# A change to a kernel

A Trainium2 kernel in raw Bass. Each change is traced through the code before it is run; then its result is given, and at the end why.

## The inputs

From the reference program:

~~~python
kernel_name = 'mk_flamingo_gated_d2_seqx_r8_54fc59'
~~~

The reference program's inputs, by name, type and shape:

~~~text
x: float32 [8, 128, 256]
fside_S2_0: float32 [128]
ctx_2048: float32 [8, 128, 256]
mask_Bx1x2048_fk1: float32 [8, 1, 256]
g_xattn: float32 [2]
g_ffn: float32 [2]
L0_xattn_k: float32 [16, 256]
L0_ffn_kernel: float32 [256, 256]
L0_ffn_bias: float32 [256]
L1_xattn_Wq: float32 [128, 128]
L1_xattn_bq: float32 [128]
L1_xattn_Wk: float32 [128, 128]
L1_xattn_bk: float32 [128]
L1_xattn_Wv: float32 [128, 128]
L1_xattn_bv: float32 [128]
L1_ffn_gate_w: float32 [8, 256]
L1_ffn_w_gate: float32 [8, 256, 176]
L1_ffn_w_up: float32 [8, 256, 176]
L1_ffn_w_down: float32 [8, 176, 256]
L1_ffn_sw_gate: float32 [256, 704]
L1_ffn_sw_up: float32 [256, 704]
L1_ffn_sw_down: float32 [704, 256]
L1_ffn_shared_gate_w: float32 [256, 1]
~~~

## The kernel

This version passes the check below. Parts that the changes do not touch are left out, as marked.

~~~python
import concourse.bass as bass
from concourse import mybir
from contextlib import ExitStack
B, TOK, L = 8, 128, 256
NH0, HD0 = 16, 8
NH1, HD1 = 16, 8
NE, EI, SI = 8, 176, 704
NI = NE * EI + SI
NCH = -(-NI // 128)
WCOLS = 2 * 128 + 2 * 128 + L + 128
NEG = 1000000.0
QMAX = 127.0
ROUND = 12582912.0
EPS = 1e-05
NO = 2 * B
BD = 6
RQ = 32
def flamingo_program(nc, x, ctx, ctxT, mask, maskT, kpad, skip, gains, kern, biasq, wqkvT, bqk, bv,
                     routerT, wpack, ident_d, heads_d, earlier_d, out):
    f32, f32r, bf16 = mybir.dt.float32, mybir.dt.float32r, mybir.dt.bfloat16
    ALU, ACT, AX = mybir.AluOpType, mybir.ActivationFunctionType, mybir.AxisListType
    ds = bass.ds
    stack = ExitStack()
    with stack:
        def sb(name, shape, dt=f32):
            return stack.enter_context(nc.sbuf_tensor(name, shape, dt))
        def sem(name):
            return stack.enter_context(nc.semaphore(name))
        X = sb("X", [128, B, L])
        C = sb("C", [128, B, L])
        XN = sb("XN", [128, B, L])
        CT = sb("CT", [128, 2, B, TOK])
        VT = sb("VT", [128, 2, B, TOK])
        OT = sb("OT", [128, 2, B, TOK])
        CG = sb("CG", [128, B, L])
        T = sb("T", [128, 4, L])
        KVP = sb("KVP", [128, 4, 1024])
# ... lines 38 to 59 left out
        MB = sb("MB", [128, B, L])
        msk = sb("msk", [B, L])
        HI = sb("HI", [128, B, L], f32r)
        LO = sb("LO", [128, B, L], f32r)
        VA = sb("VA", [128, 2 * B, 128])
        QS = [sb(f"QS{j}", [128, 4, 2, L], f32r) for j in range(4)]
        KS = [sb(f"KS{j}", [128, 4, 2, L], f32r) for j in range(4)]
        Q2 = sb("Q2", [128, 2, 2, L], f32r)
        NM = sb("NM", [128, 2, 2, 2, 128], f32r)
# ... lines 69 to 72 left out
        FX = [sb(f"FX{r}", [128, 2 * L]) for r in range(2)]
# ... lines 74 to 76 left out
        def row(t):
            return t.rearrange("p h l -> p (h l)")
        def flat(t):
            return t.rearrange("p a b l -> p (a b l)")
# ... lines 81 to 83 left out
        OV = [T[:, 2 * r:2 * r + 2, :].rearrange("p s l -> p (s l)") for r in range(2)]
        qb = T[:, :, :].rearrange("p j l -> p (j l)").bitcast(bf16).rearrange("p (b l) -> p b l", b=B)
        qbT = osb[:, 0, :, :].rearrange("p j l -> p (j l)").bitcast(bf16).rearrange("p (k b t) -> p k b t", k=2, b=B)
        def token_group(t, n):
            return t[:, :, 4 * n:4 * n + 4, :]
        CR = VA[:, :, :].rearrange("p (k b) t -> p k b t", k=2)
        VZ = [flat(t[:, :, :, :])[:, 0:1024].rearrange("p (k g a c) -> p k g a c", k=2, g=4, a=4) for t in (CT, OT)]
        VD = [flat(t[:, :, :, :])[:, 1024:1536] for t in (CT, OT)]
        SWAP = [16 + c for c in range(16)] + list(range(16))
        KHI, KLO = (KVP[:, 2 * r:2 * r + 2, :].rearrange("p a n -> p (a n)").bitcast(f32r) for r in range(2))
        PRO = [KVP[:, i // 2, (i % 2) * 512:(i % 2) * 512 + 512] for i in range(8)]
        KF = VT[:, :, :, :].rearrange("p k b t -> p (k b t)")
        VF = VT[:, :, :, :].rearrange("p k b t -> p (k b t)")
        QF = row(CG[:, :, :])
        PRE = [osb[:, i // 2, 2 * (i % 2):2 * (i % 2) + 2, :].rearrange("p j l -> p (j l)") for i in range(4)]
        PRE += [QF[:, i * 512:(i + 1) * 512] for i in range(3)] + [row(XN[:, :, :])[:, 1024:1536]]
        PR = (PRE, PRO)
        AQ = row(HI[0:B, :, :]).rearrange("p (r l) -> p r l", r=8)
        AK = row(LO[0:B, :, :]).rearrange("p (r l) -> p r l", r=8)
        XT = VT
        XTH = row(HI[:, :, :]).rearrange("p (k b t) -> p k b t", k=2, b=B)
        XTL = row(LO[:, :, :]).rearrange("p (k b t) -> p k b t", k=2, b=B)
        WST = [row(C[:, :, :])[:, r * 1024:r * 1024 + WCOLS] for r in range(2)]
        SIL = [KVP[:, 2, r * 512:(r + 1) * 512] for r in range(2)]
        TU = [KVP[:, 3, r * 512:(r + 1) * 512] for r in range(2)]
        HH = [osb[:, 0, 2 * r:2 * r + 2, :].rearrange("p a l -> p (a l)") for r in range(2)]
        WHI = [flat(QS[r][:, :, :, :])[:, 0:WCOLS] for r in range(4)]
        WLO = [flat(KS[r][:, :, :, :])[:, 0:768] for r in range(4)]
        HHI = [flat(QS[r][:, :, :, :])[:, 1024:1536] for r in range(2)]
        HLO = [flat(KS[r][:, :, :, :])[:, 1024:1536] for r in range(2)]
        CBT = [flat(QS[t][:, :, :, :])[:, 1536:2048] for t in range(2)]
        ZR = flat(KS[0][:, :, :, :])[:, 1536:2048]
        R1, R2 = (QF[:, c:c + 256].rearrange("p (b i j) -> p b i j", b=B // 2, i=NE) for c in (1536, 1792))
        rt = sb("rt", [128, 2, NE + 1])
        LG = sb("LG", [128, B, NE + 1])
        EX = sb("EX", [128, B, NE])
        early = sb("early", [128, NE, NE])
        rank = sb("rank", [128, B, NE])
        CB = sb("CB", [128, B, NE + 1])
        PS = stack.enter_context(nc.psum_tensor("PS", [128, 8, 512], f32))
        def banks(a, n):
            return PS[:, a:a + n, :].rearrange("p a c -> p (a c)")
        def scratch(name, shape):
            return nc.dram_tensor(name, shape, f32, kind="Internal").ap()
# ... lines 128 to 131 left out
        names = """ctx_in cr_in ct_in consts_in kern_in attn_in msk_in mask_in router_in
# ... lines 133 to 137 left out
            side_done parts_done swap_done sums_done ready
            x3_done xt_ps xt_done xth_done xtl_done l_ps l_done l_exp cb_done
            cbt_ps cbt_done cbt_zero whi_done wlo_done
            guc_g guc_u guc_c sil_done t_done h_done hhi_done hlo_done down_half down_done y_done out_done""".split()
        S = {n: sem(n) for n in names}
# ... lines 143 to 150 left out
        def need(eng, name, n):
            if not (isinstance(n, int) and n <= 0):
                eng.wait_ge(S[name], n)
        def after(eng, ins, name, n):
            ins.then_inc(S[name], 1)
            eng.wait_ge(S[name], n)
        def head_of(a, g):
            return 4 * g + a
        def use_of_max(o):
            return 9 * o - 3 if o else 0
        def use_of_score(o, i):
            return 9 * o + 1 + i + i // 5
        def turn_bank(use):
            return (4, 5, 7)[use % 3]
        def places(o):
            return o // 4, (o // 2) % 2, 2 * (o % 2)
        def backwards(t):
            return t.rearrange("p b (k l) -> p b k l", k=2)[:, :, :, 127::-1]
        class Steps:
            def __init__(self, eng, name):
                self.eng, self.name, self.n = eng, name, 0
            def tick(self, ins):
                ins.then_inc(S[self.name], 1)
                self.n += 1
            def sync(self):
                self.eng.wait_ge(S[self.name], self.n)
            def link(self, ins):
                self.tick(ins)
                self.sync()
# ... lines 180 to 185 left out
            def load_T(i):
                for j in range(4):
                    need(sp, "y_ps", 4 * i + j - 3)
                    sp.dma_start(T[:, j, :], shifted[ds(4 * i + j, 1), :, :].rearrange("h p l -> (h p) l")).then_inc(T_in[j], 16)
# ... lines 190 to 215 left out
            def stack(dst, parts, src, j, done):
                for r in parts:
                    sp.dma_start(dst[j][r:128:4, :, :, :].bitcast(f32), src[:, 512 * j:512 * j + 512].bitcast(f32)).then_inc(done, 16)
# ... lines 219 to 229 left out
            def load_w(c, r, first=False):
                if not first:
                    sp.wait_ge(S["whi_done"], c - 1)
                    sp.wait_ge(S["wlo_done"], c - 1)
                sp.dma_start(WST[r], wpack[ds(c, 1), :, :].rearrange("c p n -> (c p) n")).then_inc(w_in[r], 16)
            def regroup(b):
                sp.wait_ge(S["ov_done"], b + 1)
                for r in range(2):
                    sp.dma_start(od_dram[b, :, r].rearrange("g t c q -> g (t c) q"), OV[b % 2][:, r * L:(r + 1) * L]).then_inc(S["od_out"], 16)
                sp.wait_ge(S["od_out"], 32 * (b + 1))
                need(sp, "rc_done", b - 1)
                for s in range(2):
                    sp.dma_start(dc[64 * s:64 * s + 64, b % 2, :],
                                 od_dram[b, :, :, 1, HD1 * s].rearrange("g r (e q) -> (g r) e q", e=8)).then_inc(dc_in[b % 2], 16)
                need(sp, "x3_done", 3 * (b - 1) + 1 if b > 1 else 0)
                sp.dma_start(VD[b % 2][:, 0:L], od_dram[b, :, :, 0].rearrange("g r c q -> (g r) c q")).then_inc(vn_in[b % 2], 16)
            def give_back(b):
                sp.wait_ge(S["rc_done"], b + 1)
                for s in range(2):
                    sp.dma_start(rd_dram[b].rearrange("(m s) (e q) -> s m e q", s=2, e=8)[s], rc[64 * s:64 * s + 64, b % 2, :]).then_inc(S["rd_out"], 16)
                sp.wait_ge(S["rd_out"], 32 * (b + 1))
                sp.dma_start(VD[b % 2][:, L:2 * L], rd_dram[b].unsqueeze(1).to_broadcast([NH1, HD1, L])).then_inc(rd_in[b % 2], 16)
# ... lines 252 to 275 left out
        def _(act):
# ... lines 277 to 309 left out
            def take_k(n):
                act.wait_ge(S["kp_ps"], n + 1)
                act.activation(KF[:, n * 512:(n + 1) * 512], PS[:, 4 + n, :], ACT.Identity, bias=bqk_sb[:, 1:2]).then_inc(S["k_t"], 1)
            def take_v(n):
                act.wait_ge(S["vp_ps"], n + 1)
                for i in range(4 * n, 4 * n + 4):
                    act.activation(VA[:, i, :], PS[:, n, (i % 4) * 128:(i % 4 + 1) * 128], ACT.Copy, scale=smt[:, i:i + 1]).then_inc(S["v_t"], 1)
            def high(n, dst, src, ready, done):
                act.wait_ge(S[ready], n + 1)
                act.activation(dst[:, n * 512:(n + 1) * 512], src[:, n * 512:(n + 1) * 512], ACT.Copy).then_inc(S[done], 1)
            def round_in(t):
                act.wait_ge(S["xs_done"], t + 1)
                for b in range(4 * t, 4 * t + 4):
                    act.activation(CG[:, b, :], XN[:, b, :], ACT.Identity, bias=rnd[:, 0:1], scale=small[:, 8, b:b + 1]).then_inc(S["xr_done"], 1)
            def turn_in(t):
                b = slice(4 * t, 4 * t + 4)
                act.wait_ge(S["xq_t"], t + 1)
                act.activation(qb[:, b, :], CG[:, b, :], ACT.Copy, bias=-ROUND).then_inc(S["xq_done"], 1)
                act.wait_ge(S["qT_ps"], t + 1)
                act.activation(qbT[:, :, b, :], PS[:, t, :].bitcast(bf16).rearrange("p (k b t) -> p k b t", k=2, b=4),
                               ACT.Copy).then_inc(S["qT_done"], 1)
            def round_out(t):
                act.wait_ge(S["ys_done"], t + 1)
                for b in range(4 * t, 4 * t + 4):
                    act.activation(CG[:, b, :], CG[:, b, :], ACT.Identity, bias=rnd[:, 0:1], scale=small[:, 12, b:b + 1]).then_inc(S["yr_done"], 1)
# ... lines 335 to 356 left out
            def exp_head(o, i):
                act.wait_ge(S["e_ps"], 8 * o + i + 1)
                if i % 4 == 0:
                    need(act, "pv_done", 2 * o - 3 + i // 4 if o > 1 else 0)
                act.activation(PR[o % 2][i], PS[:, turn_bank(use_of_score(o, i)), :], ACT.Exp).then_inc(S["p_done"], 1)
            def take_q2(o):
                act.wait_ge(S["aux_ps"], o + 1)
                need(act, "e_ps", 8 * (o - 1))
                act.activation(Q2[:, o % 2, :, :].rearrange("p a l -> p (a l)"), PS[:, turn_bank(use_of_max(o)), :], ACT.Copy).then_inc(S["q2_done"], 1)
            def take_parts(b):
                act.wait_ge(S["pv_done"], 4 * b + 4)
                need(act, "od_out", 32 * BD)
                need(act, "swap_done", b - BD)
                for e in range(2):
                    act.activation(OV[0][:, e * L:(e + 1) * L], PS[:, 6, e * L:(e + 1) * L], ACT.Copy, scale=side[:, 1 - e:2 - e]).then_inc(S["parts_done"], 1)
# ... lines 372 to 385 left out
            def router_exp(t):
                b = slice(4 * t, 4 * t + 4)
                act.wait_ge(S["l_done"], 2 * t + 2)
                act.activation(EX[:, b, :], EX[:, b, :], ACT.Exp).then_inc(S["l_exp"], 1)
                act.activation(CB[:, b, NE:NE + 1], LG[:, b, NE:NE + 1], ACT.Exp, scale=-1.0).then_inc(S["l_exp"], 1)
            router_exp(0)
            take_parts(B - 1)
            def turned_high(n, b):
                act.wait_ge(S["xt_done"], n)
                act.activation(XTH[:, :, b, :], XT[:, :, b, :], ACT.Copy).then_inc(S["xth_done"], 1)
            def split_w(i, r):
                act.wait_ge(w_in[r % 2], 16 * (2 * i + r // 2) + (64 if isinstance(i, int) and i == NCH // 4 else 16))
                if isinstance(i, int) and i == 0:
                    act.wait_ge(S["e_ps"], 8 * NO)
                    act.wait_ge(S["whi_done"], 3)
                else:
                    act.wait_ge(S["down_done"], 8 * i + r - 3)
                act.activation(WHI[r], WST[r % 2], ACT.Copy).then_inc(S["whi_done"], 1)
            def act_silu(i, m):
                n = 8 * i + m
                act.wait_ge(S["guc_g"], n + 1)
                need(act, "t_done", n - 1)
                act.activation(SIL[m % 2], PS[:, 4 + (3 * m) % 4, :], ACT.Silu).then_inc(S["sil_done"], 1)
            def act_hi(i, m):
                n = 8 * i + m
                act.wait_ge(S["h_done"], n + 1)
                need(act, "down_done", n - 1)
                act.activation(HHI[m % 2], HH[m % 2], ACT.Copy).then_inc(S["hhi_done"], 1)
            def act_chunks(i, first=False, last=False):
                for m in range(8):
                    if first and m == 0:
                        split_w(0, 3)
                    elif m < 2 and not first:
                        split_w(i, m + 2)
                    elif m == 6 or (m == 7 and not last):
                        split_w(i + 1, m - 6)
                    if not (first and m == 3):
                        act_silu(i, m)
                    if first and m == 2:
                        turned_high(2, slice(4, 7))
                    act_hi(i, m)
                    if first and m == 2:
                        act_silu(i, 3)
                        turned_high(3, slice(7, 8))
                    if first and m == 3:
                        router_exp(1)
            act_chunks(0, first=True)
# ... lines 433 to 438 left out
        def _(pool):
            def power(k, b=slice(0, B)):
                pool.wait_ge(S["var_done"], k)
                pool.tensor_tensor(rstd[:, b], ve[:, b], mhalf[:, b], ALU.pow).then_inc(S["rstd_done"], 1)
            after(pool, pool.memset(mhalf[:, :], -0.5), "const_set", 1)
            after(pool, pool.memset(rnd[:, :], ROUND), "const_set", 2)
            power(1, slice(0, 4))
            power(2, slice(4, 8))
            pool.wait_ge(S["cr_in"], 16)
            vt16 = VT[:, :, :, :].rearrange("p k b t -> p (k b) t")
            cr16 = CR.rearrange("p k b t -> p (k b) t")
            def product(h):
                need(pool, "y_ps", h - 1)
                v = vt16[:, :, h * HD0:(h + 1) * HD0].unsqueeze(2).to_broadcast([128, 2 * B, HD0, HD0])
                c = cr16[:, :, h * HD0:(h + 1) * HD0].unsqueeze(3).to_broadcast([128, 2 * B, HD0, HD0])
                o = KVP[:, h % 2, :].rearrange("p (n j i) -> p n j i", n=2 * B, j=HD0)
                if h == 0:
                    for half, done in enumerate(("kv_first", "kv_done")):
                        n = slice(half * B, half * B + B)
                        pool.wait_ge(S["vt_done"], 2 * half + 2)
                        pool.tensor_tensor(o[:, n], v[:, n], c[:, n], ALU.mult).then_inc(S[done], 1)
                else:
                    pool.tensor_tensor(o, v, c, ALU.mult).then_inc(S["kv_done"], 1)
# ... lines 462 to 471 left out
            def low(n, dst, src, hi, ready, done):
                c = slice(n * 512, (n + 1) * 512)
                pool.wait_ge(S[ready], n + 1)
                pool.tensor_tensor(dst[:, c], src[:, c], hi[:, c].bitcast(f32), ALU.subtract).then_inc(S[done], 1)
            def mask_k(n):
                c = slice(n * 512, (n + 1) * 512)
                pool.wait_ge(S["k_t"], n + 1)
                pool.tensor_tensor(KF[:, c], KF[:, c], row(MB[:, :, :])[:, c], ALU.mult).then_inc(S["k_done"], 1)
            def clear_values():
                for r in range(2):
                    pool.memset(VZ[r].rearrange("p k g a c -> p (k g a c)"), 0.0).then_inc(S["vz_zero"], 1)
                pool.wait_ge(S["vz_zero"], 2)
                for r in range(2):
                    for s in range(2):
                        half = VZ[r].rearrange("p k g (e s) c -> p (k g e) s c", s=2)
                        pool.memset(half[:, :, s, 16 + HD1 * s:16 + HD1 * s + HD1], 1.0).then_inc(S["vz_zero"], 1)
            def spread_v(b):
                need(pool, "pv_done", 4 * b - 4)
                for s in range(2):
                    dst = VZ[b % 2].rearrange("p k g (e s) c -> p (k g e) s c", s=2)[:, :, s, HD1 * s:HD1 * s + HD1]
                    src = VA[:, 2 * b:2 * b + 2, :].rearrange("p k (m s d) -> p (k m) s d", s=2, d=HD1)[:, :, s, :]
                    pool.tensor_copy(dst, src).then_inc(S["vz_done"], 1)
            pool.wait_ge(S["mask_in"], 32)
            for n in range(4):
                mask_k(n)
            power(3, slice(0, 4))
            pool.wait_ge(S["ot_part"], NH0)
            pool.wait_ge(S["xn_done"], B + 4)
            for n in range(3):
                low(n, KLO, KF, KHI, "k_hi", "k_lo")
            power(4, slice(4, 8))
            pool.wait_ge(S["xn_done"], 2 * B)
            low(3, KLO, KF, KHI, "k_hi", "k_lo")
# ... lines 505 to 508 left out
            spread_v(1)
            power(5, slice(0, 4))
            pool.wait_ge(S["aux_out"], 32)
            for n in range(2):
                low(n, row(LO[:, :, :]), QF, row(HI[:, :, :]), "q_hi", "q_lo")
            power(6, slice(4, 8))
            for n in range(2, 4):
                low(n, row(LO[:, :, :]), QF, row(HI[:, :, :]), "q_hi", "q_lo")
            def negate_max(o):
                pool.wait_ge(S["s_used"], 4 * o + 4)
                need(pool, "aux_ps", o - 1)
                src = negm[:, o % 2, :, :, :]
                rows = NM[:, o % 2, :, :, :].rearrange("p a h (g r) -> p a g h r", r=32)
                after(pool, pool.tensor_copy(rows[:, :, :, :, 19], src), "nm_done", 2 * o + 1)
                pool.tensor_tensor(rows[:, :, :, :, 23], src, rows[:, :, :, :, 19].bitcast(f32), ALU.subtract).then_inc(S["nm_done"], 1)
            def add_attention(b):
                r = b % 2
                if b < BD:
                    pool.wait_ge(vn_in[r], 16 * (b // 2) + 16)
                    pool.wait_ge(rd_in[r], 16 * (b // 2) + 16)
                else:
                    pool.wait_ge(S["ov_done"], b + 1)
                    pool.wait_ge(S["ready"], b - BD + 1)
                d = VD[r] if b < BD else FX[r]
                n = d[:, 0:L]
                after(pool, pool.tensor_tensor(n, n, d[:, L:2 * L], ALU.mult), "x3_done", 3 * b + 2)
                after(pool, pool.tensor_tensor(n, n, MB[:, b, :], ALU.mult), "x3_done", 3 * b + 3)
                pool.tensor_tensor(X[:, b, :], X[:, b, :], n, ALU.add).then_inc(S["x3_done"], 1)
            negate_max(0)
            negate_max(1)
            pool.wait_ge(S["x3_done"], 1)
            def split_low(c, r):
                pool.wait_ge(S["whi_done"], c + 1)
                pool.tensor_tensor(WLO[r], WST[r % 2][:, 0:768], WHI[r][:, 0:768].bitcast(f32), ALU.subtract).then_inc(S["wlo_done"], 1)
            def split_ahead(c):
                pool.wait_ge(S["e_ps"], 32 * (c + 1))
                pool.wait_ge(w_in[c % 2], 16 * (c // 2) + 16)
                pool.tensor_copy(WHI[c], WST[c % 2]).then_inc(S["whi_done"], 1)
                split_low(c, c)
            def clear(*tiles):
                for t in tiles:
                    pool.memset(t.bitcast(f32), 0.0).then_inc(S["cbt_zero"], 1)
            def normalise(k, bs):
                pool.wait_ge(S["rstd_done"], k)
                for b in bs:
                    pool.tensor_scalar(XN[:, b, :], X[:, b, :], mv[:, b, 0:1], rstd[:, b:b + 1], ALU.subtract, ALU.mult).then_inc(S["xn_done"], 1)
            for o in range(NO - 2):
                negate_max(o + 2)
                if o % 2 == 0 and o > 0:
                    spread_v(o // 2 + 1)
                if o % 2 == 1 and o > 4:
                    add_attention((o - 5) // 2)
                if o == 4:
                    pool.wait_ge(S["e_ps"], 32)
                    clear(CBT[0], ZR)
                if o == 6:
                    split_ahead(0)
                if o == 8:
                    power(7, slice(0, 2))
                    normalise(7, range(2))
                if o == 10:
                    split_ahead(1)
                    clear(CBT[1])
                if o == 12:
                    split_ahead(2)
            power(8, slice(2, 4))
            add_attention(B - 3)
            add_attention(B - 2)
            power(9, slice(4, 7))
            pool.wait_ge(S["pv_done"], 2 * NO - 2)
            normalise(9, range(4, 7))
            add_attention(B - 1)
            split_low(3, 3)
            power(10, slice(7, 8))
            normalise(10, range(7, 8))
            for n, b in enumerate((slice(4, 7), slice(7, 8))):
                pool.wait_ge(S["xth_done"], n + 2)
                pool.tensor_tensor(XTL[:, :, b, :], XT[:, :, b, :], XTH[:, :, b, :].bitcast(f32), ALU.subtract).then_inc(S["xtl_done"], 1)
            with pool.Fori(1, NCH // 4) as i:
                for r in range(4):
                    split_low(4 * i + r, r)
            split_low(NCH - 1, 0)
        @block.vector
        def _(dve):
            st = Steps(dve, "dstep")
            link, tick = st.link, st.tick
            def statistics(bs):
                for b in bs:
                    tick(dve.bn_stats(bst[:, b, :], X[:, b, :]))
            def variance(bs):
                st.sync()
                for b in bs:
                    tick(dve.bn_aggr(mv[:, b, :], bst[:, b, :]))
                st.sync()
                b = slice(bs[0], bs[-1] + 1)
                dve.tensor_scalar(ve[:, b], mv[:, b, 1], EPS, None, ALU.add).then_inc(S["var_done"], 1)
            def normalise(k, bs, mirror=False):
                dve.wait_ge(S["rstd_done"], k)
                for b in bs:
                    xb, o = X[:, b:b + 1, :], XN[:, b:b + 1, :]
                    if mirror:
                        xb, o = backwards(xb), o.rearrange("p b (k l) -> p b k l", k=2)
                    dve.tensor_scalar(o, xb, mv[:, b, 0:1], rstd[:, b:b + 1], ALU.subtract, ALU.mult).then_inc(S["xn_done"], 1)
            def scale_of(amax, scale, inv, zero, done=None):
                link(dve.tensor_scalar(zero, amax, 0.0, None, ALU.is_equal))
                link(dve.scalar_tensor_tensor(out=scale, in0=amax, scalar=1.0 / QMAX, in1=zero, op0=ALU.mult, op1=ALU.add))
                if done:
                    after(dve, dve.reciprocal(inv, scale), *done)
                else:
                    link(dve.reciprocal(inv, scale))
            link(dve.memset(ones[:, :], 1.0))
            for t in range(2):
                dve.wait_ge(x_in[t], 16)
                statistics(range(4 * t, 4 * t + 4))
                variance(range(4 * t, 4 * t + 4))
            for t in range(2):
                normalise(t + 1, range(4 * t, 4 * t + 4), mirror=True)
# ... lines 626 to 641 left out
            def quantise_bias():
                dve.wait_ge(S["bias_in"], 16)
                link(dve.tensor_reduce(small[:, 2, 0:1], bqb[:, :], AX.X, ALU.max, apply_absolute_value=True))
                scale_of(small[:, 2, 0:1], small[:, 3, 0:1], small[:, 4, 0:1], small[:, 5, 0:1])
                link(dve.tensor_scalar(bqb[:, :], bqb[:, :], small[:, 4, 0:1], ROUND, ALU.mult, ALU.add))
                link(dve.tensor_scalar(bqb[:, :], bqb[:, :], ROUND - QMAX, ROUND + QMAX, ALU.max, ALU.min))
                link(dve.tensor_scalar(bqb[:, :], bqb[:, :], ROUND, small[:, 3, 0:1], ALU.subtract, ALU.mult))
# ... lines 649 to 651 left out
            def gate_rows(i, heads_of=range(4)):
                for j in heads_of:
                    h, r = 4 * i + j, j % 2
                    dve.wait_ge(S["y_ps"], h + 1)
                    need(dve, "ot_part", h - 1)
                    c = ct16[:, :, ds(h * HD0, HD0)].unsqueeze(2).to_broadcast([128, 2 * B, HD0, HD0])
                    y = banks(2 * r, 2).rearrange("p (n j i) -> p n j i", n=2 * B, j=HD0)
                    yx = KVP[:, 2 + r, :].rearrange("p (n j i) -> p n j i", n=2 * B, j=HD0)
                    after(dve, dve.tensor_tensor(yx, y, c, ALU.mult), "yx_done", h + 1)
                    dve.tensor_reduce(ot16[:, :, ds(h * HD0, HD0)], yx, AX.X, ALU.add).then_inc(S["ot_part"], 1)
# ... lines 662 to 678 left out
            def add_mixer(n):
                c = slice(n * 512, (n + 1) * 512)
                dve.wait_ge(S["ot_ps"], n + 1)
                dve.scalar_tensor_tensor(out=row(X[:, :, :])[:, c], in0=PS[:, 4 + n, :], scalar=tg[:, 0:1],
                                         in1=row(X[:, :, :])[:, c], op0=ALU.mult, op1=ALU.add).then_inc(S["x1_done"], 1)
            amax, sx, inv, zero, ymax, sy, yinv, yz = (small[:, n, :] for n in range(6, 14))
            def scale_in(t):
                b = slice(4 * t, 4 * t + 4)
                dve.wait_ge(S["xn_done"], B + 4 * t + 4)
                link(dve.tensor_reduce(amax[:, b], XN[:, b, :], AX.X, ALU.max, apply_absolute_value=True))
                scale_of(amax[:, b], sx[:, b], inv[:, b], zero[:, b], ("xs_done", t + 1))
            def clip_in(t):
                cg = QF[:, 1024 * t:1024 * t + 1024]
                dve.wait_ge(S["xr_done"], 4 * t + 4)
                dve.tensor_scalar(cg, cg, ROUND - QMAX, ROUND + QMAX, ALU.max, ALU.min).then_inc(S["xq_t"], 1)
            def take_out(t):
                for n in range(4 * t, 4 * t + 4):
                    if n % 2 == 0:
                        dve.wait_ge(S["f_ps"], n // 2 + 1)
                    tick(dve.scalar_tensor_tensor(out=CG[:, n, :], in0=PS[:, 4 + n // 2, (n % 2) * L:(n % 2 + 1) * L], scalar=sx[:, n:n + 1],
                                                  in1=skb[:, :], op0=ALU.mult, op1=ALU.mult))
            def bias_out(t):
                b = slice(4 * t, 4 * t + 4)
                st.sync()
                link(dve.tensor_tensor(CG[:, b, :], CG[:, b, :], bqb[:, :].unsqueeze(1).to_broadcast([128, 4, L]), ALU.add))
            def largest_out(t):
                b = slice(4 * t, 4 * t + 4)
                link(dve.tensor_reduce(ymax[:, b], CG[:, b, :], AX.X, ALU.max))
            def scale_out(t):
                b = slice(4 * t, 4 * t + 4)
                link(dve.tensor_scalar(ymax[:, b], ymax[:, b], 0.0, None, ALU.max))
                scale_of(ymax[:, b], sy[:, b], yinv[:, b], yz[:, b], ("ys_done", t + 1))
                link(dve.tensor_scalar(sy[:, b], sy[:, b], tg[:, 2:3], None, ALU.mult))
            def add_mlp(t):
                cg = QF[:, 1024 * t:1024 * t + 1024]
                dve.wait_ge(S["yr_done"], 4 * t + 4)
                link(dve.tensor_scalar(cg, cg, ROUND, ROUND + QMAX, ALU.max, ALU.min))
                for b in range(4 * t, 4 * t + 4):
                    tick(dve.tensor_scalar(CG[:, b, :], CG[:, b, :], ROUND, sy[:, b:b + 1], ALU.subtract, ALU.mult))
                st.sync()
                x = row(X[:, :, :])[:, 1024 * t:1024 * t + 1024]
                after(dve, dve.tensor_tensor(x, x, cg, ALU.add), "x2_done", t + 1)
            def take_q(n):
                c = slice(n * 512, (n + 1) * 512)
                dve.wait_ge(S["q_ps"], n + 1)
                dve.scalar_tensor_tensor(out=QF[:, c], in0=PS[:, 4 + n, :], scalar=bqk_sb[:, 0:1], in1=row(MB[:, :, :])[:, c],
                                         op0=ALU.add, op1=ALU.mult).then_inc(S["q_done"], 1)
# ... lines 726 to 730 left out
            statistics(half_a)
            variance(half_a)
            add_mixer(2)
            add_mixer(3)
# ... lines 735 to 738 left out
            statistics(half_b)
            variance(half_b)
            quantise_bias()
            clip_in(0)
# ... lines 743 to 751 left out
            statistics(half_a)
            variance(half_a)
            bias_out(1)
            normalise(5, half_a)
# ... lines 756 to 760 left out
            statistics(half_b)
            variance(half_b)
            normalise(6, half_b)
            take_q(2)
            take_q(3)
            def maximum(o, p):
                dve.wait_ge(S["s_ps"], 4 * o + p + 1)
                if p == 0:
                    need(dve, "nm_done", 2 * o - 2)
                g = 2 * (p % 2)
                dve.tensor_reduce(negm[:, o % 2, p // 2, g:g + 2, :], banks(g, 2).rearrange("p (g h s) -> p g h s", g=2, h=2),
                                  AX.X, ALU.max, negate=True).then_inc(S["s_used"], 1)
            def take_ov(b):
                dve.wait_ge(S["pv_done"], 4 * b + 4)
                need(dve, "od_out", 32 * (b - 1))
                dve.tensor_copy(OV[b % 2], PS[:, 6, :]).then_inc(S["ov_done"], 1)
            def finish(b):
                sums, inv = FX[b % 2][:, 0:L], OV[1][:, 0:L]
                dve.wait_ge(S["parts_done"], 2 * (b - BD) + 2)
                need(dve, "ready", b - BD)
                after(dve, dve.stream_shuffle(OV[1], OV[0], SWAP), "swap_done", b - BD + 1)
                dve.scalar_tensor_tensor(out=inv, in0=PS[:, 6, L:2 * L], scalar=side[:, 1:2], in1=inv, op0=ALU.mult, op1=ALU.add).then_inc(S["sums_done"], 1)
                dve.scalar_tensor_tensor(out=sums, in0=PS[:, 6, 0:L], scalar=side[:, 0:1], in1=OV[1][:, L:2 * L],
                                         op0=ALU.mult, op1=ALU.add).then_inc(S["ov_done"], 1)
            def invert(b):
                dve.wait_ge(S["sums_done"], b - BD + 1)
                dve.reciprocal(FX[b % 2][:, L:2 * L], OV[1][:, 0:L]).then_inc(S["ready"], 1)
            def reciprocal_of(b):
                dve.wait_ge(dc_in[b % 2], 32 * (b // 2) + 32)
                need(dve, "rd_out", 32 * (b - 1))
                dve.reciprocal(rc[:, b % 2, :], dc[:, b % 2, :]).then_inc(S["rc_done"], 1)
            for o in range(2):
                for p in range(4):
                    maximum(o, p)
            def sums_of(b):
                dve.wait_ge(S["x3_done"], 3 * (b + 1) + 1)
                statistics([b])
            for o in range(NO - 2):
                for p in range(4):
                    maximum(o + 2, p)
                    if o % 2 == 0 and o > 0 and p == 0:
                        take_ov(o // 2 - 1)
                    if o % 2 == 0 and o > 3 and p == 3:
                        reciprocal_of(o // 2 - 2)
                if o in (6, 8, 10):
                    sums_of((o - 6) // 2)
                if o == 8:
                    variance(range(2))
            def take_x(n, b, src):
                dve.wait_ge(S["xt_ps"], n)
                after(dve, dve.tensor_copy(XT[:, :, b, :], src.rearrange("p (k b t) -> p k b t", k=2, t=TOK)), "xt_done", n)
            def route(t):
                b = slice(4 * t, 4 * t + 4)
                n = B // 2
                dve.wait_ge(S["l_ps"], t + 1)
                link(dve.tensor_copy(LG[:, b, :], PS[:, 2, 0:n * (NE + 1)].rearrange("p (b e) -> p b e", b=n)))
                lg = LG[:, b, 0:NE]
                after(dve, dve.tensor_reduce(small[:, 14, b], lg, AX.X, ALU.max), "l_done", 2 * t + 1)
                after(dve, dve.tensor_tensor(EX[:, b, :], lg, small[:, 14, b].unsqueeze(2).to_broadcast([128, n, NE]), ALU.subtract), "l_done", 2 * t + 2)
                lj = lg.unsqueeze(2).to_broadcast([128, n, NE, NE])
                li = lg.unsqueeze(3).to_broadcast([128, n, NE, NE])
                tick(dve.tensor_tensor(R1, lj, li, ALU.is_gt))
                link(dve.tensor_tensor(R2, lj, li, ALU.is_equal))
                r1, r2 = (t.rearrange("p b i j -> p b (i j)") for t in (R1, R2))
                link(dve.tensor_tensor(r2, r2, early[:, :, :].rearrange("p i j -> p (i j)").unsqueeze(1).to_broadcast([128, n, NE * NE]), ALU.mult))
                link(dve.tensor_tensor(r1, r1, r2, ALU.add))
                link(dve.tensor_reduce(rank[:, b, :], R1, AX.X, ALU.add))
            def expert_weights(t):
                b = slice(4 * t, 4 * t + 4)
                dve.wait_ge(S["l_exp"], 2 * t + 2)
                tick(dve.tensor_scalar(CB[:, b, NE:NE + 1], CB[:, b, NE:NE + 1], 1.0, None, ALU.add))
                link(dve.scalar_tensor_tensor(out=EX[:, b, :], in0=rank[:, b, :], scalar=1.5, in1=EX[:, b, :], op0=ALU.is_lt, op1=ALU.mult))
                tick(dve.reciprocal(CB[:, b, NE:NE + 1], CB[:, b, NE:NE + 1]))
                link(dve.tensor_reduce(small[:, 14, b], EX[:, b, :], AX.X, ALU.add))
                link(dve.reciprocal(small[:, 15, b], small[:, 14, b]))
                dve.tensor_tensor(CB[:, b, 0:NE], EX[:, b, :], small[:, 15, b].unsqueeze(2).to_broadcast([128, B // 2, NE]), ALU.mult).then_inc(S["cb_done"], 1)
            def split_weights(t):
                dve.wait_ge(S["cbt_ps"], t + 1)
                high, low = CBT[t][0:NE + 1, :], CBT[t][32:32 + NE + 1, :]
                after(dve, dve.tensor_copy(high, PS[0:NE + 1, 3, :]), "cbt_done", 2 * t + 1)
                dve.tensor_tensor(low, PS[0:NE + 1, 3, :], high.bitcast(f32), ALU.subtract).then_inc(S["cbt_done"], 1)
            def gate_hidden(i, m):
                multiply_gates(i, m)
                low_hidden(i, m)
            def multiply_gates(i, m):
                n = 8 * i + m
                dve.wait_ge(S["sil_done"], n + 1)
                dve.wait_ge(S["guc_u"], n + 1)
                after(dve, dve.tensor_tensor(TU[m % 2], SIL[m % 2], PS[:, 4 + (3 * m + 1) % 4, :], ALU.mult), "t_done", n + 1)
                dve.wait_ge(S["guc_c"], n + 1)
                need(dve, "hlo_done", n - 1)
                dve.tensor_tensor(HH[m % 2], TU[m % 2], PS[:, 4 + (3 * m + 2) % 4, :], ALU.mult).then_inc(S["h_done"], 1)
            def low_hidden(i, m):
                n = 8 * i + m
                dve.wait_ge(S["hhi_done"], n + 1)
                need(dve, "down_done", n - 1)
                dve.tensor_tensor(HLO[m % 2], HH[m % 2], HHI[m % 2].bitcast(f32), ALU.subtract).then_inc(S["hlo_done"], 1)
            reciprocal_of(BD - 1)
            sums_of(3)
            variance(range(2, 4))
            dve.wait_ge(S["rstd_done"], 8)
            for b in range(2, 4):
                dve.tensor_scalar(XN[:, b, :], X[:, b, :], mv[:, b, 0:1], rstd[:, b:b + 1], ALU.subtract, ALU.mult).then_inc(S["xn_done"], 1)
            finish(B - 2)
            invert(B - 2)
            sums_of(4)
            for j in range(4):
                dve.wait_ge(q_in[j], 48)
            take_x(1, slice(0, 4), banks(2, 2))
            after(dve, dve.tensor_copy(token_group(XTH, 0), token_group(XT, 0)), "xth_done", 1)
            dve.tensor_tensor(token_group(XTL, 0), token_group(XT, 0), token_group(XTH, 0).bitcast(f32), ALU.subtract).then_inc(S["xtl_done"], 1)
            dve.wait_ge(S["router_in"], 32)
            route(0)
            expert_weights(0)
            sums_of(5)
            sums_of(6)
            variance(range(4, 7))
            finish(B - 1)
            dve.wait_ge(S["cbt_zero"], 3)
            split_weights(0)
            multiply_gates(0, 0)
            invert(B - 1)
            low_hidden(0, 0)
            multiply_gates(0, 1)
            low_hidden(0, 1)
            take_x(2, slice(4, 7), banks(2, 2)[:, 0:768])
            sums_of(7)
            variance(range(7, 8))
            gate_hidden(0, 2)
            take_x(3, slice(7, 8), PS[:, 3, 256:512])
            multiply_gates(0, 3)
            route(1)
            low_hidden(0, 3)
            expert_weights(1)
            split_weights(1)
            for m in range(4, 8):
                gate_hidden(0, m)
            with dve.Fori(1, NCH // 4) as i:
                for m in range(8):
                    gate_hidden(i, m)
            gate_hidden(NCH // 4, 0)
            for b in (0, 1, 4, 5, 2, 3, 6, 7):
                dve.wait_ge(*((S["down_half"], 1) if b % 4 < 2 else (S["down_done"], 2 * NCH - 1)))
                dve.scalar_tensor_tensor(out=X[:, b, :], in0=PS[:, b // 2, (b % 2) * L:(b % 2 + 1) * L], scalar=tg[:, 3:4],
                                         in1=X[:, b, :], op0=ALU.mult, op1=ALU.add).then_inc(S["y_done"], 1)
        @block.tensor
        def _(pe):
            mm = pe.matmul
            def wake(n):
                o = ones[:, :].bitcast(bf16)
                for _ in range(n):
                    mm(PS[:, 3, 0:256], o[:, 0:128], o, start=True, stop=True)
            pe.wait_ge(S["dstep"], 1)
            wake(36)
            pe.wait_ge(S["id_in"], 16)
            pe.wait_ge(S["kern_in"], 16)
            for f in range(2):
                for d in range(2):
                    last = pe.transpose(PS[:, 2, f * L + d * 128:f * L + d * 128 + 128], kw[:, d, f * 128:(f + 1) * 128], ident[:, :])
            last.then_inc(S["kt_ps"], 1)
            for n in range(4):
                k = n // 2
                for b in range(4 * (n % 2), 4 * (n % 2) + 4):
                    pe.wait_ge(S["xn_done"], b + 1)
                    last = pe.transpose(PS[:, 4 + n, (b % 4) * 128:(b % 4 + 1) * 128], XN[:, b, k * 128:(k + 1) * 128], ident[:, :])
                last.then_inc(S["vt_ps"], 1)
            wake(16)
            def convolve(i, heads_of=range(4)):
                for j in heads_of:
                    h, r = 4 * i + j, j % 2
                    pe.wait_ge(T_in[j], 16 * i + 16)
                    if isinstance(h, int) and h == 0:
                        pe.wait_ge(S["kv_first"], 1)
                    else:
# ... lines 935 to 939 left out
                    mm(PS[:, 2 * r + 1, :], far, kv[:, 0, :], start=True, stop=False)
                    if isinstance(h, int) and h == 0:
                        pe.wait_ge(S["kv_done"], 1)
                    mm(PS[:, 2 * r + 1, :], near, kv[:, 1, :], start=False, stop=True).then_inc(S["y_ps"], 1)
# ... lines 944 to 981 left out
            def stay_warm(bank, n):
                for _ in range(n):
                    mm(PS[:, bank, :], identb[:, :], kq[:, :, :].rearrange("p k f -> p (k f)"), start=True, stop=True)
# ... lines 985 to 1019 left out
            def max_pair(o, p):
                j, b2, a0 = places(o)
                a = a0 + p // 2
                if o % 4 == 0 and p == 0:
                    pe.wait_ge(q_in[j], 48)
                need(pe, "s_used", 4 * o + p - 1)
                for half in range(2):
                    for g in (2 * (p % 2), 2 * (p % 2) + 1):
                        rows = slice(32 * g, 32 * g + RQ)
                        last = mm(PS[:, g, half * L:(half + 1) * L], QS[j][rows, a, b2, half * 128:(half + 1) * 128],
                                  KS[j][rows, a, b2, :], start=True, stop=True)
                last.then_inc(S["s_ps"], 1)
            def bank_free(use):
                octet, at = (use - 3 - 1) // 9, (use - 3 - 1) % 9
                if use < 3:
                    pe.wait_ge(S["q_done"], 4)
                elif at == 5 and octet == NO - 1:
                    pe.wait_ge(S["p_done"], 8 * octet + 3)
                elif use == 3 or at == 5:
                    pe.wait_ge(S["q2_done"], octet + 2)
                else:
                    pe.wait_ge(S["p_done"], 8 * octet + at + (1 if at < 5 else 0))
            def add_max(o):
                j, b2, a0 = places(o)
                bank = turn_bank(use_of_max(o))
                pe.wait_ge(S["nm_done"], 2 * o + 2)
                bank_free(use_of_max(o))
                mm(PS[:, bank, :], identr[:, :], QS[j][:, a0:a0 + 2, b2, :], start=True, stop=False, skip_group_check=True)
                for a in range(2):
                    for half in range(2):
                        c = a * L + half * 128
                        last = mm(PS[:, bank, c:c + 128], NM[:, o % 2, a, half, :], identr[:, :], start=False, stop=(a + half == 2), skip_group_check=True)
                last.then_inc(S["aux_ps"], 1)
            def score(o, i):
                j, b2, a0 = places(o)
                a, g = i // 4, i % 4
                if i == 0:
                    pe.wait_ge(S["q2_done"], o + 1)
                bank = turn_bank(use_of_score(o, i))
                bank_free(use_of_score(o, i))
                rows = slice(32 * g, 32 * g + RQ)
                for k in range(2):
                    last = mm(PS[:, bank, k * L:(k + 1) * L], KS[j][rows, a0 + a, b2, k * 128:(k + 1) * 128],
                              Q2[rows, o % 2, a, :], start=True, stop=True)
                last.then_inc(S["e_ps"], 1)
            def weigh(o, a):
                b, first = o // 2, o % 2 == 0
                if first and a == 0:
                    pe.wait_ge(S["vz_done"], 2 * b + 2)
                    pe.wait_ge(S["vz_zero"], 6)
# ... lines 1070 to 1072 left out
                for k in range(2):
                    for g in range(4):
                        last = mm(PS[32 * g:32 * g + 32, 6, c], VZ[b % 2][:, k, g, 2 * (o % 2) + a, :], PR[o % 2][4 * a + g][:, k * L:(k + 1) * L],
                                  start=(first and a == 0 and k == 0), stop=(not first and a == 1 and k == 1), skip_group_check=True)
                last.then_inc(S["pv_done"], 1)
            stay_warm(3, 12)
# ... lines 1079 to 1095 left out
                def ahead(p):
                    if o + 2 < NO:
                        max_pair(o + 2, p)
                    elif p < len(between):
                        between[p]()
# ... lines 1101 to 1121 left out
            def turn_x(parts, signal=True):
                for k, b, dst in parts:
                    pe.wait_ge(S["xn_done"], 3 * B + b + 1)
                    last = pe.transpose(dst, XN[:, b, k * 128:(k + 1) * 128], ident[:, :])
                if signal:
                    last.then_inc(S["xt_ps"], 1)
            def place(c):
                return banks(2, 2)[:, c * 128:c * 128 + 128]
            def logits(t):
                pe.wait_ge(S["xt_done"], 2 * t + 1)
                for b in range(4 * t, 4 * t + 4):
                    for k in range(2):
                        last = mm(PS[:, 2, (b % 4) * (NE + 1):(b % 4 + 1) * (NE + 1)], XT[:, k, b, :], rt[:, k, :], start=(k == 0), stop=(k == 1))
                last.then_inc(S["l_ps"], 1)
            def turn_weights(t):
                pe.wait_ge(S["cb_done"], t + 1)
                for b in range(4 * t, 4 * t + 4):
                    last = pe.transpose(PS[0:NE + 1, 3, (b % 4) * 128:(b % 4 + 1) * 128], CB[:, b, :], ident[:, :])
                last.then_inc(S["cbt_ps"], 1)
            def clear(t):
                for n in range(2 * t, 2 * t + 2):
                    mm(PS[:, n, :], ZR[:, 0:128], ZR, start=True, stop=False, skip_group_check=True)
            def gate_up(i, m, t):
                products(i, m, t)
                factors(i, m, t)
            def products(i, m, t):
                n, r = 8 * i + m, m % 4 if t == m // 4 else 0
                xh, xl = token_group(XTH, t), token_group(XTL, t)
                if t == 0:
                    pe.wait_ge(S["whi_done"], 4 * i + r + 1)
                    pe.wait_ge(S["wlo_done"], 4 * i + r + 1)
                for part, ready, count, signal in ((0, "h_done", n - 1, "guc_g"), (1, "sil_done", n, "guc_u")):
                    need(pe, ready, count)
                    o = PS[:, 4 + (3 * m + part) % 4, :]
                    for k in range(2):
                        c = slice(256 * part + 128 * k, 256 * part + 128 * k + 128)
                        mm(o, WHI[r][:, c], xh[:, k, :, :], start=(k == 0), stop=False)
                        mm(o, WHI[r][:, c], xl[:, k, :, :], start=False, stop=False)
                        last = mm(o, WLO[r][:, c], xh[:, k, :, :], start=False, stop=(k == 1))
                    last.then_inc(S[signal], 1)
            def factors(i, m, t):
                n, r = 8 * i + m, m % 4 if t == m // 4 else 0
                need(pe, "t_done", n)
                mm(PS[:, 4 + (3 * m + 2) % 4, :], WHI[r][:, 768:896], CBT[t], start=True, stop=True).then_inc(S["guc_c"], 1)
            def down(i, m, t):
                n, r = 8 * i + m, m % 4 if t == m // 4 else 0
                pe.wait_ge(S["hhi_done"], n + 1)
                pe.wait_ge(S["hlo_done"], n + 1)
                for b in range(4):
                    o = PS[:, 2 * t + b // 2, (b % 2) * L:(b % 2 + 1) * L]
                    c = slice(128 * b, 128 * b + 128)
                    mm(o, HHI[m % 2][:, c], WHI[r][:, 512:768], start=False, stop=False, skip_group_check=True)
                    mm(o, HHI[m % 2][:, c], WLO[r][:, 512:768], start=False, stop=False, skip_group_check=True)
                    last = mm(o, HLO[m % 2][:, c], WHI[r][:, 512:768], start=False, stop=False, skip_group_check=True)
                last.then_inc(S["down_done"], 1)
            def pe_chunks(i):
                for m in range(8):
                    gate_up(i + (m + 1) // 8, (m + 1) % 8, (m + 1) % 8 // 4)
                    down(i, m, m // 4)
            def turn_early(k):
                pe.wait_ge(S["s_used"], 4 * NO)
                turn_x([(k, b, place(4 * k + b)) for b in range(4)], k == 1)
            octet(NO - 2, (lambda: None, lambda: None, lambda: turn_early(0), lambda: turn_early(1)))
            pe.wait_ge(S["router_in"], 32)
            octet(NO - 1, (lambda: None, lambda: logits(0)))
            weigh(NO - 1, 1)
            pe.wait_ge(S["cbt_zero"], 3)
            pe.wait_ge(S["xtl_done"], 1)
            pe.wait_ge(S["p_done"], 8 * NO)
            products(0, 0, 0)
            turn_weights(0)
            clear(0)
            products(0, 1, 0)
            pe.wait_ge(S["cbt_done"], 2)
            pe.wait_ge(S["ov_done"], B)
            factors(0, 0, 0)
            factors(0, 1, 0)
            products(0, 2, 0)
            turn_x([(k, b, place(3 * k + b - 4)) for k in range(2) for b in range(4, 7)])
            down(0, 0, 0)
            factors(0, 2, 0)
            products(0, 3, 0)
            turn_x([(k, 7, place(6 + k)) for k in range(2)])
            down(0, 1, 0)
            logits(1)
            factors(0, 3, 0)
            down(0, 2, 0)
            pe.wait_ge(S["xtl_done"], 3)
            products(0, 4, 1)
            turn_weights(1)
            down(0, 3, 0)
            pe.wait_ge(S["cbt_done"], 4)
            clear(1)
            factors(0, 4, 1)
            for m in range(4, 8):
                gate_up((m + 1) // 8, (m + 1) % 8, (m + 1) % 8 // 4)
                down(0, m, 1)
            with pe.Fori(1, NCH // 4 - 1) as i:
                pe_chunks(i)
            def gate_up_both():
                n = 2 * NCH - 2
                pe.wait_ge(w_in[0], 16 * (NCH // 2 + 4))
                w = WST[0]
                for part, ready, count, signal in ((0, "h_done", n - 1, "guc_g"), (1, "sil_done", n, "guc_u")):
                    pe.wait_ge(S[ready], count)
                    for k in range(2):
                        c = slice(256 * part + 128 * k, 256 * part + 128 * k + 64)
                        for t in range(2):
                            last = mm(PS[64 * t:64 * t + 64, 4 + part, :], w[:, c], token_group(XT, t)[:, k, :, :],
                                      start=(k == 0), stop=(k == 1), skip_group_check=True)
                    last.then_inc(S[signal], 1)
                pe.wait_ge(S["t_done"], n)
                for t in range(2):
                    last = mm(PS[64 * t:64 * t + 64, 6, :], w[:, 768:832], CBT[t].bitcast(f32), start=True, stop=True, skip_group_check=True)
                last.then_inc(S["guc_c"], 1)
            def down_both():
                n = 2 * NCH - 2
                pe.wait_ge(S["whi_done"], NCH)
                pe.wait_ge(S["wlo_done"], NCH)
                pe.wait_ge(S["hhi_done"], n + 1)
                pe.wait_ge(S["hlo_done"], n + 1)
                for b in range(4):
                    c = slice(128 * b, 128 * b + 128)
                    for h, w in ((HHI[0], WHI[0]), (HHI[0], WLO[0]), (HLO[0], WHI[0])):
# ... lines 1246 to 1258 left out
def kernel(**inputs):
# ... lines 1260 to 1266 left out
    def hidden(experts, shared):
        w = np.concatenate([experts.transpose(1, 0, 2).reshape(L, NE * EI), shared, np.zeros((L, pad), f)], 1)
        return w.reshape(2, 128, NCH, 128).transpose(2, 1, 0, 3).reshape(NCH, 128, 256)
# ... lines 1270 to 1293 left out
    args = [nc.dram_tensor(n, v.shape, mybir.dt.from_np(v.dtype), kind="ExternalInput").ap() for n, v in arrays.items()]
    out = nc.dram_tensor("out", (B, TOK, L), mybir.dt.float32, kind="ExternalOutput").ap()
# ... lines 1296 to 1299 left out
~~~

## The check

Each version is built for the chip and then run in the instruction-level simulator with its race detector on. The run must end, and the outputs must be finite and agree with the reference within bounds. A version can fail by a data race, a semaphore race, a deadlock, NaN or inf, wrong values, a read of memory that it has not written, or a refusal by the build. The simulator fills memory that was never written with NaN and refuses most reads of bytes that still belong to an earlier tile.

## Change 1, to the kernel above

~~~diff
--- before.py
+++ after.py
@@ -553,6 +553,8 @@
                 for b in bs:
                     pool.tensor_scalar(XN[:, b, :], X[:, b, :], mv[:, b, 0:1], rstd[:, b:b + 1], ALU.subtract, ALU.mult).then_inc(S["xn_done"], 1)
             for o in range(NO - 2):
+                if o == 13:
+                    power(8, slice(2, 4))
                 negate_max(o + 2)
                 if o % 2 == 0 and o > 0:
                     spread_v(o // 2 + 1)
@@ -571,7 +573,6 @@
                     clear(CBT[1])
                 if o == 12:
                     split_ahead(2)
-            power(8, slice(2, 4))
             add_attention(B - 3)
             add_attention(B - 2)
             power(9, slice(4, 7))
@@ -800,12 +801,16 @@
                     maximum(o + 2, p)
                     if o % 2 == 0 and o > 0 and p == 0:
                         take_ov(o // 2 - 1)
+                    if o == 13 and p == 1:
+                        variance(range(2, 4))
                     if o % 2 == 0 and o > 3 and p == 3:
                         reciprocal_of(o // 2 - 2)
                 if o in (6, 8, 10):
                     sums_of((o - 6) // 2)
                 if o == 8:
                     variance(range(2))
+                if o == 12:
+                    sums_of(3)
             def take_x(n, b, src):
                 dve.wait_ge(S["xt_ps"], n)
                 after(dve, dve.tensor_copy(XT[:, :, b, :], src.rearrange("p (k b t) -> p k b t", k=2, t=TOK)), "xt_done", n)
@@ -856,8 +861,6 @@
                 need(dve, "down_done", n - 1)
                 dve.tensor_tensor(HLO[m % 2], HH[m % 2], HHI[m % 2].bitcast(f32), ALU.subtract).then_inc(S["hlo_done"], 1)
             reciprocal_of(BD - 1)
-            sums_of(3)
-            variance(range(2, 4))
             dve.wait_ge(S["rstd_done"], 8)
             for b in range(2, 4):
                 dve.tensor_scalar(XN[:, b, :], X[:, b, :], mv[:, b, 0:1], rstd[:, b:b + 1], ALU.subtract, ALU.mult).then_inc(S["xn_done"], 1)
@@ -876,16 +879,16 @@
             sums_of(6)
             variance(range(4, 7))
             finish(B - 1)
+            invert(B - 1)
             dve.wait_ge(S["cbt_zero"], 3)
             split_weights(0)
             multiply_gates(0, 0)
-            invert(B - 1)
             low_hidden(0, 0)
+            sums_of(7)
+            variance(range(7, 8))
             multiply_gates(0, 1)
             low_hidden(0, 1)
             take_x(2, slice(4, 7), banks(2, 2)[:, 0:768])
-            sums_of(7)
-            variance(range(7, 8))
             gate_hidden(0, 2)
             take_x(3, slice(7, 8), PS[:, 3, 256:512])
             multiply_gates(0, 3)
~~~

### Trace

1. The hunks in order.
- Pool loop: at o == 13, `power(8, slice(2, 4))` (ve, rstd, var_done, rstd_done) goes ahead of `negate_max(15)`.
- Pool: the same call after the loop is removed.
- Vector loop: `variance(range(2, 4))` enters o == 13 after p == 1, and `sums_of(3)` enters at the end of o == 12 (X, bst, mv, ve, x3_done, dstep, var_done).
- Vector: that pair is removed after `reciprocal_of(BD - 1)`.
- Vector tail: `invert(B - 1)` moves ahead of `split_weights(0)`. `sums_of(7)` and `variance(range(7, 8))` move ahead of `multiply_gates(0, 1)`.

2. Can `sums_of(3)` be met at o == 12? It waits x3_done >= 13. Each `add_attention(b)` ends at 3b+4, above an initial 1 that Pool waits for, so b = 3 gives 13. Pool calls it at o = 11, since (11-5)//2 = 3. First comes `negate_max(13)`, needing s_used 56, supplied by `maximum(13, 3)` at Vector o = 11. `add_attention(3)` needs vn_in[1] and rd_in[1] at 32, so ov_done 4 (`take_ov(3)`, o = 8) and rc_done 4 (`reciprocal_of(3)`, o = 10). All of these lie ahead of the new wait.

3. Could the sync queue hold `give_back(3)` behind something later? Its issue order is left out. `regroup(5)` wants ov_done 6 (`take_ov(5)` at o = 12, p = 0) and `give_back(4)` wants rc_done 5 (o = 12, p = 3), both issued before `sums_of(3)`. `load_w(4)` wants whi_done 3, from `split_ahead(2)` at Pool o = 12, which follows `add_attention(3)` anyway. The new block therefore adds no cycle visible in printed lines.

4. Does `power(8)` ahead of `negate_max(15)` close a cycle? It waits var_done 8. The increments are 2 at the start, 4 from the half_a/half_b calls, the seventh at o == 8, the eighth at o == 13. Vector reaches the eighth after `maximum(15, 1)`, whose waits are s_ps 62 and nm_done 28, the latter from `negate_max(13)`. PE's `max_pair(15, 1)` needs s_used 60, complete with octet 14. `negate_max(15)` itself needs s_used 64, hence `maximum(15, 3)`, which lies after the variance. So `power(8)` demands strictly less than its neighbour already did. `octet` is partly left out, but nothing that depended on `negate_max(15)` could have preceded `max_pair(15, 3)`.

5. Are the statistics ordered? bst[2] came from o == 10 and bst[3] from o == 12; `variance` begins with `st.sync()` on dstep and syncs again after bn_aggr, before writing ve. The maxima between add no dstep tick. `power(8)` writes rstd[2:4] after var_done 8, behind `normalise(5)` on Vector's FIFO. The reader still has `dve.wait_ge(S["rstd_done"], 8)`.

6. Could an earlier rstd_done 8 confuse xn_done or XN? Pool's `normalise(7)` gives 25 and 26 before `power(8)`; Vector gives 27 and 28. `normalise(9)` follows `add_attention(6)`, which waits ready 1 from `invert(6)`, behind Vector's writes. XN rows 2 and 3 are columns 512 to 1023; the PRE alias is 1024 to 1535. No overlap.

7. Removed places: the x3_done 13 wait is earlier on the same queue, so later instructions keep that ordering.

8. `invert(7)` waits sums_done 2, raised in `finish(7)` just above. It reads OV[1] and writes the upper half of FX[1], neither used by `split_weights(0)`. Pool reads FX[1] only after ov_done 8 and ready 2. It touches no PSUM.

9. Does `sums_of(7)` before `multiply_gates(0, 1)` deadlock? It needs x3_done 25, from `add_attention(7)`. Ahead of that Pool needs var_done 9 (`variance(range(4, 7))`, earlier on Vector), pv_done 30 (already implied by `finish(7)` through `take_parts(7)`'s wait on 32), ov_done 8 and ready 2. The moved `invert(7)` precedes. Pool's `split_low(3, 3)` comes after `add_attention(7)`, so no gate work is required.

10. Does an earlier `power(10)` let `normalise(10)` overwrite something? It writes XN row 7, columns 1792 to 2047, outside the PRE alias; PE reads it after xn_done 32. mv[7] and ve[7] follow var_done 10. The gate calls keep their order and waits, so the banks 4 to 7 rotation is only delayed.

11. No fault survives. The riskiest item is Vector's block on x3_done 13 at o == 12, closed by `add_attention((o - 5) // 2)` at Pool o = 11. The forecast is a pass, with the unseen sync order as the residue.

Verdict before the run: it passes the check (chance of passing: 88 in 100).

### Result

The version failed with a data race.

~~~text
PsumBankConflict: PSUM bank conflict (core 0): PE WRITE(PS) and the earlier DVE READ(PS) both use PSUM bank 3, partitions 0-31, and nothing orders them: the earlier instruction is DVE instruction #317 and engine PE is only synchronized with DVE instructions through #315.
Prior Instruction I-1997 : DVE TensorCopy wait:S[xt_ps]>=2 out=[dt.float32@VT_set+512:[[2048, 128], [1024, 2], [1, 384]]] in=[dt.float32@PS_set+1024:[[4096, 128], [1, 768]]]  update:S[xt_done]++1
Current Instruction I-3932 :  PE Matmult wait:S[xn_done]>=32 out=[dt.float32@PS_set+1792:[[4096, 128], [1, 128]]] in=[dt.float32@ident_set:[[128, 128], [1, 128]], dt.float32@XN_set+1792:[[2048, 128], [1, 128]]] start_tensor_calc=True stop_tensor_calc=True is_transpose=True tile_size=(128, 128) tile_position=(0, 0) 
~~~

## Trying a fix

PE's transpose of `XN` row 7, released by `xn_done` >= 32, writes `PS` from offset 1792: bank 3, columns 256 to 511. DVE's earlier `take_x(2, ...)` reads `banks(2, 2)[:, 0:768]`, which includes bank 3, columns 0 to 255. Columns differ, but the bank and partitions 0-31 are shared. Before the change, `variance(range(7, 8))` followed `take_x(2, ...)`, so `var_done` 10, then `power(10)`, `normalise(10, ...)` and `xn_done` 32 carried that copy's completion to PE. Moving `sums_of(7)` and `variance(range(7, 8))` ahead of `multiply_gates(0, 1)` cut this chain. PE must learn that the copy is complete before its third `turn_x`. A wait for `xt_done` 2 there states exactly that and keeps the early statistics. `logits(1)` already waits for `xt_done` 3, so no second place needs it.

~~~diff
--- before.py
+++ after.py
@@ -1205,4 +1205,5 @@
             factors(0, 2, 0)
             products(0, 3, 0)
+            pe.wait_ge(S["xt_done"], 2)
             turn_x([(k, 7, place(6 + k)) for k in range(2)])
             down(0, 1, 0)
~~~

`xt_done` reaches 2 only when `take_x(2, ...)` completes, so both row 7 transposes come after its read. The risk is a deadlock. The copy needs `xt_ps` 2 and `low_hidden(0, 1)`; the latter needs `hhi_done` 2, fed by `factors(0, 1, 0)`, and all PE work for these precedes the wait. The third `xt_done` increment needs `xt_ps` 3, which follows the wait. Another ordering lost by the earlier statistics could still show, but none is visible. Chance of passing: 90 in 100.

The patched version passed the check.

The pass confirms that PE's wait cures the bank conflict. It only keeps the row 7 transposes behind the copy, where the kernel before the change kept them too; no hunk was proven alone, and the patched version was not run on a chip. The range "columns 256 to 511" is that of the pair of transposes; the one in the message fills 256 to 383.

## Why change 1 failed

The Trainium skill's PSUM page gives the rule: two engines may not use one bank in one quadrant at the same time, even at disjoint columns. Before the change, Vector's program order put the copy, and the wait for `xt_done` 2 that `after` places behind it, ahead of the last statistics; PE itself waited for no count of the copy before its write. By that page an overlap on a chip raises `PSUM_COLLISION` and can corrupt the read; whether the two overlap in time there is not shown.

The trace in hindsight. Step 10 stopped short. Its "PE reads it after xn_done 32" is true, but it treats that count as a signal about `XN` alone. No step looked at the destination `place(6 + k)` of the transposes it releases, or at banks 2 and 3; step 10 considered only banks 4 to 7. Step 11's "No fault survives" was therefore false.

Step 7 closed the removed places with only the x3_done 13 wait. The old place of `variance(range(7, 8))`, behind `take_x(2, ...)`, went unlisted. `return banks(2, 2)[:, c * 128:c * 128 + 128]`, together with the diff's order of `take_x` and `variance`, showed the lost order. The waits in `factors(0, 2, 0)` (t_done 2) and `products(0, 3, 0)` (h_done 2) do not replace it: both counts come from `multiply_gates(0, 1)` at the latest, ahead of the copy.

The counts in steps 2, 4 and 9 recount correctly, though step 4 gives `maximum(15, 1)` the `nm_done` 28 wait that `maximum(15, 0)` makes just before it; step 9 asked only about deadlock.

To carry over. When a producer moves earlier past a PSUM access on its own queue, follow its semaphore to the instructions that it releases on other engines, directly or through a chain, and check whether one of them uses the same bank in the same quadrant. The old program order may have been the only thing guarding it.
